# A change to a kernel

A Trainium2 kernel in raw Bass. Each change is traced through the code before it is run; then its result is given, and at the end why.

## The inputs

From the reference program:

~~~python
kernel_name = 'mk_decoder_postln_d1_seqx_r4_9bcf09'
~~~

The reference program's inputs, by name, type and shape:

~~~text
x: float32 [8, 256, 256]
ctx_1024: float32 [8, 120, 256]
L0_attn_Wq: float32 [4, 256, 256]
L0_attn_Wk: float32 [4, 256, 256]
L0_attn_Wv: float32 [4, 256, 256]
L0_attn_Wo: float32 [4, 256, 256]
L0_attn_bo: float32 [4, 256]
L0_attn_ln1_g: float32 [4, 256]
L0_attn_ln1_b: float32 [4, 256]
L0_attn_W1: float32 [4, 256, 1024]
L0_attn_b1: float32 [4, 1024]
L0_attn_W2: float32 [4, 1024, 256]
L0_attn_b2: float32 [4, 256]
L0_attn_ln2_g: float32 [4, 256]
L0_attn_ln2_b: float32 [4, 256]
L0_xattn_Wq: float32 [256, 1024]
L0_xattn_Wkv: float32 [256, 2048]
L0_xattn_Wout: float32 [1024, 256]
L0_xattn_bout: float32 [256]
L0_ffn_fc1_A: float32 [64, 256, 64]
L0_ffn_fc1_B: float32 [64, 64, 1024]
L0_ffn_fc2_A: float32 [64, 1024, 64]
L0_ffn_fc2_B: float32 [64, 64, 256]
L0_ffn_fc1_logits: float32 [64]
L0_ffn_fc2_logits: float32 [64]
~~~

## The kernel

This version passes the check below. Parts that the changes do not touch are left out, as marked.

~~~python
from contextlib import ExitStack
import concourse.bass as bass
from concourse import mybir
F32 = mybir.dt.float32
F32R = mybir.dt.float32r
BF16 = mybir.dt.bfloat16
I32 = mybir.dt.int32
ALU = mybir.AluOpType
ACT = mybir.ActivationFunctionType
AX_X = mybir.AxisListType.X
P = 128
B, T, D = 8, 256, 256
DC = D // P
DEPTH = 4
FF = 4 * D
# ... lines 16 to 19 left out
TILES = 4
TOK = TILES * P
ITEMS = B * T // TOK
# ... lines 23 to 31 left out
def build(nc, x_in, Wq, Wk, Wv, Wo, bo, ln1_g, ln1_b, W1, b1, W2, b2, ln2_g, ln2_b,
          ctx_in, Wkv, Wout, bout, fc1_A, fc1_B, fc2_A, fc2_B, fc1_logits, fc2_logits, out):
    with ExitStack() as ctx:
        def sb(name, shape, dt=F32):
            return ctx.enter_context(nc.sbuf_tensor(name, shape, dt))
        def sem(name):
            return ctx.enter_context(nc.semaphore(name))
        x = sb("x", [P, ITEMS * TILES, D])
        wa = sb("wa", [P, 2, DC, 768], F32R)
        wo = sb("wo", [P, 2, DC, D], F32R)
        w1 = sb("w1", [P, 2, DC, FF], F32R)
# ... lines 43 to 50 stand in the diff
        b1_rows = sb("b1_rows", [DEPTH * FC, P])
        slot_mark = sb("slot_mark", [P, 2])
        loaded_mark = sb("loaded_mark", [P, ITEMS * TILES])
        ident = sb("ident", [P, P])
# ... lines 55 to 59 left out
        xt = [sb("xt1", [P, 2, DC, TOK], F32R), sb("xt2", [P, 2, DC, TOK], F32R)]
        ht = sb("ht", [P, 2, FC, TOK], F32R)
        scratch = sb("scratch", [P, 9760])
        v8 = scratch[:, 0:1056].rearrange("p (t h e) -> p t h e", t=TILES, h=2 * NH)
        qk = scratch[:, 1056:2080].rearrange("p (t d) -> p t d", t=TILES)
        qexp = scratch[:, 2080:2592].rearrange("p (t d) -> p t d", t=TILES)
        qf = scratch[:, 2080:2592]
        kexp = scratch[:, 2592:3104].rearrange("p (t d) -> p t d", t=TILES)
        qnt = scratch[:, 3104:3616]
# ... lines 69 to 74 stand in the diff
        wvt = scratch[:, 2048:4096].rearrange("p (j i) -> p j i", j=FC)
        wout_raw = raw_a[:, :, :].rearrange("p c n -> p (c n)").rearrange("p (j n) -> p j n", j=FC)
        ctxt = raw_a[:, :, :].rearrange("p c (b t) -> p c b t", b=B)
        wv_raw = raw_f[:, :].rearrange("p (c n) -> p c n", c=DC)
        big_raw = scratch[:, 4096:8192].rearrange("p (r n) -> p r n", r=4)
        small_raw = raw_f[:, 1024:2048].rearrange("p (r n) -> p r n", r=4)
        ctx_mean = sb("ctx_mean", [P, DC, B])
        tstats, tmv = sb("tstats", [P, TILES, 6]), sb("tmv", [P, TILES, 2])
        tvar, trstd = sb("tvar", [P, TILES]), sb("trstd", [P, TILES])
        top = scratch[0:PRIMS, 8736:9760]
# ... lines 85 to 94 left out
        mv = [sb("mv1", [P, TILES, 2]), sb("mv2", [P, TILES, 2])]
        var = [sb("var1", [P, TILES]), sb("var2", [P, TILES])]
        rstd = [sb("rstd1", [P, TILES]), sb("rstd2", [P, TILES])]
# ... lines 98 to 103 left out
        wvo = ctxn[:, :, :, :].rearrange("p b t n -> p (b t n)")[:, 0:512].rearrange("p (c n) -> p c n", c=DC)
# ... lines 105 to 107 left out
        at = sb("at", [P, 2, DC, TOK], F32R)
        big = [[buf[:, i, :, :].rearrange("p c n -> p (c n)") for i in range(2)] for buf in (at, xt[0])]
        small = [[kt[:, i, D * r:D * r + D] for i in range(2)] for r in range(2)]
# ... lines 111 to 119 left out
        x_loaded = [sem(f"x_loaded{p}") for p in range(ITEMS)]
        raw_a_loaded, raw_w1_loaded, raw_w2_loaded = sem("raw_a_loaded"), sem("raw_w1_loaded"), sem("raw_w2_loaded")
        vec_a_loaded, vec_f_loaded, b1_loaded = sem("vec_a_loaded"), sem("vec_f_loaded"), sem("b1_loaded")
        const_step, const_ready, zero_ready = sem("const_step"), sem("const_ready"), sem("zero_ready")
        wa_hi, wa_ready, wo_hi, wo_ready = sem("wa_hi"), sem("wa_ready"), sem("wo_hi"), sem("wo_ready")
        w1_hi, w1_ready, w2_hi, w2_ready = sem("w1_hi"), sem("w1_ready"), sem("w2_hi"), sem("w2_ready")
        ln_stats = [sem("ln1_stats"), sem("ln2_stats")]
# ... lines 127 to 133 stand in the diff
        xt_hi = [sem("xt1_hi"), sem("xt2_hi")]
        xt_lo = [sem("xt1_lo"), sem("xt2_lo")]
        qk_psum, q_hi, k_hi, q_lo, k_lo = sem("qk_psum"), sem("q_hi"), sem("k_hi"), sem("q_lo"), sem("k_lo")
        tok_psum, tok_out = sem("tok_psum"), sem("tok_out")
        qmax_done, qsub_done, qexp_done, kexp_done = sem("qmax_done"), sem("qsub_done"), sem("qexp_done"), sem("kexp_done")
        qsum_done, qrec_done, qn_done, krelu_done, kf_done = (
            sem("qsum_done"), sem("qrec_done"), sem("qn_done"), sem("krelu_done"), sem("kf_done"))
        qnt_psum, qnt_out, ctx_psum, kcum_done, krec_done, ctxn_done, lin_psum, lin_hi, lin_lo = (
            sem("qnt_psum"), sem("qnt_out"), sem("ctx_psum"), sem("kcum_done"), sem("krec_done"),
            sem("ctxn_done"), sem("lin_psum"), sem("lin_hi"), sem("lin_lo"))
        s_psum, smax_done, nmax_done, exp_done = sem("s_psum"), sem("smax_done"), sem("nmax_done"), sem("exp_done")
        pt_psum, pt_out_act, pt_out_dve, pv_psum, prec_done, aloc_done = (
            sem("pt_psum"), sem("pt_out_act"), sem("pt_out_dve"), sem("pv_psum"), sem("prec_done"), sem("aloc_done"))
        al_psum, al_hi, al_lo, wo_psum, res1 = sem("al_psum"), sem("al_hi"), sem("al_lo"), sem("wo_psum"), sem("res1")
        h_psum, gelu_done, h_hi, h_lo, y_psum, res2 = (
            sem("h_psum"), sem("gelu_done"), sem("h_hi"), sem("h_lo"), sem("y_psum"), sem("res2"))
        top_wcol_psum = sem("top_wcol_psum")
        b1_turn = sem("b1_turn")
        stored, b1_psum, b1_ready = sem("stored"), sem("b1_psum"), sem("b1_ready")
        logits_loaded, top_const, top_step, top_exp, top_sum, top_w, top_idx, top_wcol, index_ready = (
            sem(n) for n in ("logits_loaded", "top_const", "top_step", "top_exp", "top_sum", "top_w", "top_idx",
                             "top_wcol", "index_ready"))
        x0_loaded, wv_loaded, wout_loaded, ctx_loaded, bout_loaded = (
            sem(n) for n in ("x0_loaded", "wv_loaded", "wout_loaded", "ctx_loaded", "bout_loaded"))
        big_loaded = [sem(f"big_loaded{r}") for r in range(4)]
        small_loaded = [sem(f"small_loaded{r}") for r in range(4)]
        t_sum, t_stats, t_mv, t_var, t_rstd, t_norm, t_bout = (
            sem(n) for n in ("t_sum", "t_stats", "t_mv", "t_var", "t_rstd", "t_norm", "t_bout"))
        wvt_psum, wvt_out, wvo_psum, wvo_out, ctxt_psum, ctxt_out, ctx_sum, ctxt_ready, cross_psum, cross_added = (
            sem(n) for n in ("wvt_psum", "wvt_out", "wvo_psum", "wvo_out", "ctxt_psum", "ctxt_out", "ctx_sum",
                             "ctxt_ready", "cross_psum", "cross_added"))
        at_psum, big_hi, big_lo, small_hi, small_lo, pair_done, comp_hi, comp_lo = (
            sem(n) for n in ("at_psum", "big_hi", "big_lo", "small_hi", "small_lo", "pair_done", "comp_hi", "comp_lo"))
        f_xt_psum, f_xt_hi, f_xt_lo, f_h_psum, f_gelu, f_h_hi, f_h_lo, f_y_psum, f_res = (
            sem(n) for n in ("f_xt_psum", "f_xt_hi", "f_xt_lo", "f_h_psum", "f_gelu", "f_h_hi", "f_h_lo", "f_y_psum",
# ... lines 169 to 171 left out
        def slot(p):
            return slice(TILES * p, TILES * p + TILES)
        def w1_part(k):
            c, s = k // 2, k % 2
            def dst(i):
                return w1[:, i, c, :].rearrange("q (m p) -> q p m", p=P)[:, 64 * s:64 * s + 64, :]
            return dst, A[:, k, :].rearrange("q (p m) -> q p m", m=FC)
# ... lines 179 to 182 left out
        def w2_part(k):
            def dst(i):
                return w2[:, i, 2 * k:2 * k + 2, :].rearrange("p m n -> p (m n)")
            return dst, A[:, k, :]
        def load_a(sp, l, first=False):
            if not first:
                sp.wait_ge(wo_ready, l)
            for i, (w, lo, hi, at_col) in enumerate((
                    (Wq, 0, P, 0), (Wk, 0, P, P), (Wv, 0, D, 2 * P), (Wq, P, D, 4 * P), (Wk, P, D, 5 * P),
                    (Wo, 0, D, 6 * P))):
                src = w[bass.ds(l, 1)].rearrange("a (c p) n -> p (a c) n", p=P)[:, :, lo:hi]
                sp.dma_start(raw_a[:, :, at_col:at_col + hi - lo], src).then_inc(raw_a_loaded, 16)
        def load_w1(sp, l, first=False):
            if not first:
                sp.wait_ge(w2_ready, l)
            sp.dma_start(raw_f[:, :].rearrange("p (c n) -> p c n", c=DC),
                         W1[bass.ds(l, 1)].rearrange("a (c p) n -> p (a c) n", p=P)).then_inc(raw_w1_loaded, 16)
        def load_w2(sp, l):
            sp.wait_ge(w1_ready, l + 1)
# ... lines 202 to 214 stand in the diff
            sp.dma_start(x[:, slot(0), :], x_in[0:2].rearrange("b (s p) d -> p (b s) d", p=P)).then_inc(x_loaded[0], 16)
            load_vec(sp, 0, 0)
            load_a(sp, 0, first=True)
            for p in range(1, ITEMS):
                sp.dma_start(x[:, slot(p), :],
                             x_in[2 * p:2 * p + 2].rearrange("b (s p) d -> p (b s) d", p=P)).then_inc(x_loaded[p], 16)
            sp.dma_start(b1_rows[:, :], b1.rearrange("l (m p) -> (l m) p", p=P)).then_inc(b1_loaded, 16)
            for f, lg in enumerate((fc1_logits, fc2_logits)):
                sp.dma_start(lrow[:, f, :], lg.rearrange("(a n) -> a n", a=1).broadcast_to([PRIMS, PRIMS])).then_inc(logits_loaded, 16)
                sp.dma_start(lcol[:, f:f + 1], lg.rearrange("(p o) -> p o", o=1)).then_inc(logits_loaded, 16)
            load_w1(sp, 0, first=True)
            load_vec(sp, 0, 1)
            load_w2(sp, 0)
            with sp.Fori(0, DEPTH - 1) as l:
                load_a(sp, l + 1)
                load_w1(sp, l + 1)
                load_vec(sp, l + 1, 0, 4 * l + 3)
                load_vec(sp, l + 1, 1, 4 * l + 3)
                load_w2(sp, l + 1)
# ... lines 234 to 240 stand in the diff
            sp.wait_ge(wo_psum, 16 * DEPTH)
            sp.dma_start(ctx_raw, ctx_in.rearrange("b t d -> t b d")).then_inc(ctx_loaded, 16)
            sp.wait_ge(wvt_psum, 4)
            sp.wait_ge(index_ready, 1)
            def load_pair(f, g, kk, r, peel):
# ... lines 246 to 248 left out
                for j in range(2):
                    k = sp.value_load(index[0:1, bass.ds(f * TOPK + 2 * kk + j, 1)], min_val=0, max_val=PRIMS - 1)
                    rows = slice(RANK * j, RANK * j + RANK)
                    if f == 0:
                        sp.dma_start(small_raw[:, r, :].rearrange("p (c n) -> p c n", c=DC)[:, :, rows],
                                     fc1_A[bass.ds(k, 1)].rearrange("a (c p) r -> p (a c) r", p=P)).then_inc(small_loaded[r], 16)
                        sp.dma_start(big_raw[rows, r, :],
                                     fc1_B[bass.ds(k, 1)].rearrange("a r n -> (a r) n")).then_inc(big_loaded[r], 16)
                    else:
                        sp.dma_start(big_raw[:, r, :].rearrange("p (m n) -> p m n", m=FC)[:, :, rows],
                                     fc2_A[bass.ds(k, 1)].rearrange("a (p m) r -> p (a m) r", p=P)).then_inc(big_loaded[r], 16)
                        sp.dma_start(small_raw[rows, r, :],
                                     fc2_B[bass.ds(k, 1)].rearrange("a r n -> (a r) n")).then_inc(small_loaded[r], 16)
            for r in range(4):
                if r == 2:
                    sp.wait_ge(xt_psum[1], 8 * DEPTH)
                load_pair(0, r, r, r, True)
            sp.wait_ge(wvo_psum, 2)
            sp.wait_ge(ctxt_psum, 4)
            sp.dma_start(x0, x_in.rearrange("b (s p) d -> p (b s) d", p=P)).then_inc(x0_loaded, 16)
            with sp.Fori(1, PAIRS // 4) as i:
                for r in range(4):
# ... lines 271 to 274 left out
            for p in range(ITEMS - 1):
                sp.wait_ge(t_norm, 2 * ITEMS + p + 1)
                sp.dma_start(out[2 * p:2 * p + 2].rearrange("b (s p) d -> p (b s) d", p=P), x[:, slot(p), :]).then_inc(stored, 16)
# ... lines 278 to 282 left out
        def split(pool, dst, src, hi_sem, ready, l):
            one = ones[:, :].broadcast_to([P, 2048]) if len(src.shape) == 2 else ones[:, :].rearrange(
                "p (a o) -> p a o", a=1).broadcast_to(list(src.shape))
            pool.tensor_tensor(dst[0], src, one, ALU.mult).then_inc(hi_sem, 1)
            pool.wait_ge(hi_sem, l + 1)
            pool.tensor_tensor(dst[1], src, dst[0].bitcast(F32), ALU.subtract).then_inc(ready, 1)
        def split_wa(pool, l, n=None):
            pool.wait_ge(raw_a_loaded, 96 * (l + 1))
            if n is not None:
                pool.wait_ge(tok_psum, 4 * n + 4)
            split(pool, [wa[:, i] for i in range(2)], raw_a[:, :, 0:768], wa_hi, wa_ready, l)
        def split_wo(pool, l, n=None):
            pool.wait_ge(raw_a_loaded, 96 * (l + 1))
            if n is not None:
                pool.wait_ge(wo_psum, 4 * n + 4)
            split(pool, [wo[:, i] for i in range(2)], raw_a[:, :, 768:1024], wo_hi, wo_ready, l)
        def split_w1(pool, l, n=None):
            pool.wait_ge(raw_w1_loaded, 16 * (l + 1))
            if n is not None:
                pool.wait_ge(h_psum, FC * n + FC)
            split(pool, [w1[:, i].rearrange("p c n -> p (c n)") for i in range(2)], raw_f[:, :], w1_hi, w1_ready, l)
        def split_w2(pool, l, n=None):
            pool.wait_ge(raw_w2_loaded, 16 * (l + 1))
            if n is not None:
                pool.wait_ge(y_psum, 4 * n + 4)
            split(pool, [w2[:, i].rearrange("p c n -> p (c n)") for i in range(2)], raw_f[:, :], w2_hi, w2_ready, l)
# ... lines 309 to 318 stand in the diff
            for h in range(NH):
                r = slice(E * h, E * h + E)
                last = pool.tensor_tensor(qm[r, 1, h, :], qf[r, :], qm[r, 0, h, :].bitcast(F32), ALU.subtract)
            last.then_inc(q_lo, 1)
            pool.wait_ge(q_lo, n + 1)
        def pool_h_lo(pool, n, m):
            pool.wait_ge(h_hi, FC * n + m + 1)
            pool.tensor_tensor(ht[:, 1, m, :], hf[:, m % 2, :], ht[:, 0, m, :].bitcast(F32),
                               ALU.subtract).then_inc(h_lo, 1)
        @block.gpsimd
        def _(pool):
# ... lines 330 to 359 left out
                               pattern=[[-1, PRIMS]], channel_multiplier=1).then_inc(top_const, 1)
            split_wa(pool, 0)
            pool.wait_ge(zero_ready, 1)
# ... lines 363 to 369 stand in the diff
                n = 4 * l + p + 1
# ... lines 371 to 384 stand in the diff
                if not mlp:
                    split_w2(pool, 0)
                if nxt:
# ... lines 388 to 390 left out
                    if not mlp:
# ... lines 392 to 397 left out
            step(0, -1, False, mlp=False)
            with pool.Fori(0, DEPTH - 1) as l:
                for p in range(ITEMS):
                    step(l, p, False)
            for p in range(ITEMS):
                step(DEPTH - 1, p, True)
# ... lines 404 to 408 left out
            for p in range(ITEMS):
                pool.wait_ge(res2, RES2_0 + 16 * (DEPTH - 1) + 4 * (p + 1))
                pool.tensor_tensor(x[:, slot(p), :], x[:, slot(p), :], x0[:, slot(p), :], ALU.add).then_inc(t_sum, 1)
            pool.wait_ge(bout_loaded, 16)
            for p in range(ITEMS):
                inverse_std(p)
                pool.wait_ge(t_norm, p + 1)
                pool.tensor_tensor(x[:, slot(p), :], x[:, slot(p), :],
                                   vec_a[:, 0:1, :].broadcast_to([P, TILES, D]), ALU.add).then_inc(t_bout, 1)
            for p in range(ITEMS):
                inverse_std(ITEMS + p)
            for p in range(ITEMS):
                for m in range(FC):
                    pool.wait_ge(f_h_hi, FC * p + m + 1)
                    pool.tensor_tensor(f_ht(p, 1, m), hf[:, m % 2, :], f_ht(p, 0, m).bitcast(F32),
                                       ALU.subtract).then_inc(f_h_lo, 1)
                if p:
# ... lines 426 to 432 stand in the diff
            dve.wait_ge(ln_stats[i], n + 1)
            dve.memset(carrier[:, 0:1], 0.0)
            for t in range(TILES):
                last = dve.bn_aggr(mv[i][:, t, :], stats[i][:, t, :])
# ... lines 437 to 462 stand in the diff
        def heads(ap):
            return ap.rearrange("p t (h e) -> p t h e", h=NH)
        def over_e(ap):
            return ap.rearrange("p t (h o) -> p t h o", o=1).broadcast_to([P, TILES, NH, E])
        def dve_features(dve, n):
# ... lines 468 to 472 left out
            dve.tensor_tensor(heads(qexp[:, :, :]), heads(q), over_e(qmax[:, :, :]), ALU.subtract).then_inc(qsub_done, 1)
        def dve_features2(dve, n):
# ... lines 475 to 478 left out
            dve.scalar_tensor_tensor(out=kexp[:, :, :], in0=kexp[:, :, :], scalar=1.0, in1=k,
                                     op0=ALU.min, op1=ALU.add).then_inc(kf_done, 1)
            dve.wait_ge(qexp_done, n + 1)
            dve.tensor_reduce(qsum[:, :, :], heads(qexp[:, :, :]), AX_X, ALU.add).then_inc(qsum_done, 1)
# ... lines 483 to 485 left out
            dve.tensor_tensor(heads(qexp[:, :, :]), heads(qexp[:, :, :]), over_e(qsum[:, :, :]),
                              ALU.mult).then_inc(qn_done, 1)
        def dve_ctx(dve, n, b):
            dve.wait_ge(ctx_psum, 2 * n + b + 1)
            ps = A[:, 1 - b, 0:3 * NH * HB].rearrange("p (j h e) -> p j h e", j=3, h=NH)
            dve.tensor_scalar(kcum[:, b, :], ps[:, :, 0, E], 1e-6, None, ALU.add).then_inc(kcum_done, 1)
# ... lines 492 to 494 left out
            for j in range(3):
                last = dve.scalar_tensor_tensor(
                    out=ctxn[:, b, j, :].rearrange("p (h e) -> p h e", h=NH), in0=ps[:, j, :, 0:E],
                    scalar=kcum[:, b, j:j + 1], in1=headmask[:, :, :], op0=ALU.mult, op1=ALU.mult)
# ... lines 499 to 501 left out
        def dve_lin_lo(dve, n):
            dve.wait_ge(lin_hi, n + 1)
            lo(dve, later_buckets(at[:, 1, 1, :]), later_buckets(A[:, 1, :]),
               later_buckets(at[:, 0, 1, :])).then_inc(lin_lo, 1)
        def dve_max(dve, n, b):
# ... lines 507 to 510 left out
            dve.tensor_scalar(smax[:, b, :, :], smax[:, b, :, :], -SCALE, None, ALU.mult).then_inc(nmax_done, 1)
# ... lines 512 to 515 left out
        def dve_aloc(dve, n, b):
# ... lines 517 to 520 left out
            dve.tensor_tensor(aloc[:, 2 * b:2 * b + 2, :].rearrange("p t (h e) -> p (t h) e", h=NH), ps[:, :, 0:E],
                              psum_r[:, :].rearrange("p (w o) -> p w o", o=1).broadcast_to([P, 8, E]),
                              ALU.mult).then_inc(aloc_done, 1)
        def dve_al_lo(dve, n):
            dve.wait_ge(al_hi, n + 1)
            lo(dve, at[:, 1, 0, :], A[:, 0, :], at[:, 0, 0, :]).then_inc(al_lo, 1)
        def dve_res1(dve, n, p):
            dve.wait_ge(biased[0], n + 1)
            for t in range(TILES):
                dve.wait_ge(wo_psum, 4 * n + t + 1)
                xs = x[:, TILES * p + t, :]
                dve.tensor_tensor(xs, A[:, (2, 3, 0, 1)[t], 0:D], xs, ALU.add).then_inc(res1, 1)
# ... lines 533 to 536 left out
        def dve_res2(dve, n, p, t):
# ... lines 538 to 541 left out
            dve.tensor_tensor(xs, F[:, t % 2, 0:D], xs, ALU.add).then_inc(res2, 1)
        @block.vector
        def _(dve):
            dve.memset(qm[:, :, :, :].bitcast(F32), 0.0)
            for i in range(2):
# ... lines 547 to 553 stand in the diff
                    dve.memset(loaded_mark[:, TILES * p + t:TILES * p + t + 1], 0.0).then_inc(res2, 1)
            def top_k():
                dve.wait_ge(logits_loaded, 64)
                dve.wait_ge(top_const, 5)
                dve.tensor_copy(places[:, :], places_i[:, :])
                dve.tensor_copy(own[:, :], own_i[:, :])
                for f in range(2):
                    dve.scalar_tensor_tensor(out=tie[:, f, :], in0=lrow[:, f, :], scalar=lcol[:, f:f + 1],
                                             in1=earlier[:, :], op0=ALU.is_equal, op1=ALU.mult)
                dve.tensor_reduce(lmax[:, :], lrow[:, :, :], AX_X, ALU.max).then_inc(top_step, 1)
                dve.wait_ge(top_step, 1)
                dve.tensor_scalar(lmax[:, :], lmax[:, :], -1.0, None, ALU.mult).then_inc(top_step, 1)
                for f in range(2):
                    last = dve.scalar_tensor_tensor(out=beats[:, f, :], in0=lrow[:, f, :], scalar=lcol[:, f:f + 1],
                                                    in1=tie[:, f, :], op0=ALU.is_gt, op1=ALU.add)
                last.then_inc(top_step, 1)
                dve.wait_ge(top_step, 3)
                dve.tensor_reduce(rank[:, :], beats[:, :, :], AX_X, ALU.add).then_inc(top_step, 1)
                dve.wait_ge(top_step, 4)
                dve.wait_ge(top_exp, 1)
                dve.scalar_tensor_tensor(out=lexp[:, :], in0=rank[:, :], scalar=TOPK - 0.5, in1=lexp[:, :],
                                         op0=ALU.is_lt, op1=ALU.mult).then_inc(top_step, 1)
# ... lines 576 to 581 left out
                dve.tensor_tensor(lw[:, :], lexp[:, :], lsum[:, :], ALU.mult).then_inc(top_step, 1)
                dve.wait_ge(top_step, 8)
                for f in range(2):
                    last = dve.tensor_scalar(lw_wide[:, f, :], ones64[:, :], lw[:, f:f + 1], None, ALU.mult)
                last.then_inc(top_w, 1)
                dve.wait_ge(top_idx, 1)
                dve.tensor_copy(index[:, :], F[0:1, 1, 64:64 + 2 * TOPK]).then_inc(index_ready, 1)
                dve.wait_ge(top_wcol_psum, 1)
                for j in range(2):
                    rows = slice(RANK * j, RANK * j + RANK)
# ... lines 592 to 598 stand in the diff
                last.then_inc(t_stats, 1)
            def norm_var(q, p, tiles=range(TILES)):
                dve.wait_ge(t_stats, q + 1)
                dve.memset(carrier[:, 0:1], 0.0)
# ... lines 603 to 606 left out
                dve.tensor_scalar(tvar[:, tiles[0]:tiles[-1] + 1], tmv[:, tiles[0]:tiles[-1] + 1, 1], EPS, None,
                                  ALU.add).then_inc(t_var, 1)
            def norm_scale(q, p, tiles=range(TILES)):
                dve.wait_ge(t_rstd, q + 1)
                for t in tiles:
                    xs = x[:, bass.ds(TILES * p + t, 1), :].rearrange("p a d -> p (a d)")
                    last = dve.tensor_scalar(xs, xs, tmv[:, t, 0:1], trstd[:, t:t + 1], ALU.subtract, ALU.mult)
# ... lines 614 to 618 left out
            def context():
                dve.wait_ge(wvo_psum, 2)
                for c in range(DC):
# ... lines 622 to 626 left out
                dve.tensor_reduce(ctx_mean[:, :, :], ctxt[:, :, :, 0:NKV], AX_X, ALU.add).then_inc(ctx_sum, 1)
                dve.wait_ge(ctx_sum, 1)
                for c in range(DC):
                    last = dve.tensor_scalar(ctxt[:, c, :, NKV:CB],
                                             ctx_mean[:, c, :].rearrange("p (b o) -> p b o", o=1).broadcast_to([P, B, CB - NKV]),
                                             1.0 / NKV, None, ALU.mult)
                last.then_inc(ctxt_ready, 1)
            def pair_lo(f, kk, j):
                g, r, raw = PAIRS * f + kk, j % 2, j % 4
                w = wcol[:, f, bass.ds(kk, 1)]
                bank = A[:, 4:6, :] if f == 0 or r else F[:, :, :]
                bank = bank.rearrange("p s n -> p (s n)")
                if f == 0:
                    dve.wait_ge(big_hi, g + 1)
                    dve.scalar_tensor_tensor(out=big[r][1], in0=big_raw[:, raw, :], scalar=w, in1=big[r][0].bitcast(F32),
                                             op0=ALU.mult, op1=ALU.subtract).then_inc(big_lo, 1)
                    dve.wait_ge(small_hi, g + 1)
                    lo(dve, small[r][1], A[:, 4 + r, 0:D], small[r][0]).then_inc(small_lo, 1)
                else:
                    dve.wait_ge(small_hi, g + 1)
                    dve.scalar_tensor_tensor(out=small[r][1], in0=small_raw[:, raw, :], scalar=w,
                                             in1=small[r][0].bitcast(F32), op0=ALU.mult, op1=ALU.subtract).then_inc(small_lo, 1)
                    dve.wait_ge(big_hi, g + 1)
                    for s in range(2):
                        half = slice(512 * s, 512 * s + 512)
                        last = lo(dve, big[r][1][:, half], bank[:, half], big[r][0][:, half])
                    last.then_inc(big_lo, 1)
            def pairs_lo(f, first, count, q, p):
                pair_lo(f, first, 2)
                norm_stats(q, p)
                pair_lo(f, first + 1, 3)
                norm_var(q, p)
                for j in range(2, count):
                    pair_lo(f, first + j, 2 + j)
                norm_scale(q, p)
            def composed(dst, src, k):
                dve.wait_ge(comp_hi, k + 1)
                lo(dve, dst(1), src, dst(0)).then_inc(comp_lo, 1)
            def step(l, p, last, mlp=True):
                n = 4 * l + p + 1
# ... lines 667 to 673 stand in the diff
                def y_add(t):
                    if mlp:
                        dve_res2(dve, n - 1, p, t)
                if attn:
# ... lines 678 to 684 stand in the diff
                    dve_features2(dve, n)
                    dve_max(dve, n, 0)
                h_hi(0, 1, 2, 3)
# ... lines 688 to 697 left out
                else:
                    pair_lo(0, 1, 1)
                if nxt:
# ... lines 701 to 707 stand in the diff
                    dve_pt(dve, n, 0)
                    dve_max(dve, n, 1)
                    dve_aloc(dve, n, 0)
                y_add(2)
# ... lines 712 to 724 stand in the diff
                for p in range(ITEMS):
                    step(l, p, False)
            for p in range(ITEMS):
                step(DEPTH - 1, p, True)
# ... lines 729 to 732 left out
            for u in range(2 * ITEMS):
# ... lines 734 to 739 left out
                dve.tensor_tensor(xs, A[:, CROSS_BANKS[u], :], xs, ALU.add).then_inc(cross_added, 1)
# ... lines 741 to 746 left out
            def f_xt_lo_part(p):
                for c in range(DC):
                    dve.wait_ge(f_xt_hi, 2 * p + c + 1)
                    xb = xt[(p + 1) % 2]
                    lo(dve, xb[:, 1, c, :], f_xt_bank(p, c), xb[:, 0, c, :]).then_inc(f_xt_lo, 1)
            def f_add(p, t):
                xs = x[:, TILES * p + t, :]
                dve.wait_ge(f_y_psum, TILES * p + t + 1)
                dve.tensor_tensor(xs, A[:, t, 0:D], xs, ALU.add).then_inc(f_res, 1)
# ... lines 756 to 772 left out
            for b in range(2):
                for t in (2 * b, 2 * b + 1):
                    f_add(ITEMS - 1, t)
                dve.wait_ge(f_res, TILES * (ITEMS - 1) + 2 * b + 2)
# ... lines 777 to 784 stand in the diff
        def act_qk_hi(act, n):
            for h in range(NH):
                r = slice(E * h, E * h + E)
                last = act.activation(qm[r, 0, h, :], A[r, 4, :], ACT.Copy)
            last.then_inc(q_hi, 1)
            act.wait_ge(qk_psum, 2 * n + 2)
            act.activation(kt[:, 0, :], A[:, 5, :], ACT.Copy).then_inc(k_hi, 1)
        def act_tok(act, n, t):
            act.wait_ge(tok_psum, 4 * n + t + 1)
            ps = A[:, (2, 3, 0, 1)[t], :]
            act.activation(v8[:, t, :, 0:E], ps[:, 0:2 * P].rearrange("p (h e) -> p h e", e=E), ACT.Copy)
            act.activation(qk[:, t, :], ps[:, 2 * P:4 * P], ACT.Copy).then_inc(tok_out, 1)
# ... lines 797 to 801 left out
        def act_qnt(act, n):
            act.wait_ge(qnt_psum, n + 1)
            act.activation(qnt[:, :], A[:, 0, :], ACT.Copy).then_inc(qnt_out, 1)
        def act_lin_hi(act, n):
            act.wait_ge(lin_psum, n + 1)
            act.activation(later_buckets(at[:, 0, 1, :]), later_buckets(A[:, 1, :]), ACT.Copy).then_inc(lin_hi, 1)
        def act_exp(act, n, b):
            act.wait_ge(nmax_done, 2 * n + b + 1)
            for h in range(NH):
                for w, (a, z) in enumerate(((0, P), (P, 3 * P))):
                    last = act.activation(prob[:, h, a:z], A[:, 2 + h, a:z], ACT.Exp, bias=smax[:, b, w, h:h + 1],
                                          scale=SCALE)
            last.then_inc(exp_done, 1)
        def act_pt(act, n, b):
            act.wait_ge(pt_psum, 6 * n + 3 * b + 1)
            act.activation(pt[:, 0, :], A[:, 0, :], ACT.Copy).then_inc(pt_out_act, 1)
        def act_al_hi(act, n):
            act.wait_ge(al_psum, n + 1)
            act.activation(at[:, 0, 0, :], A[:, 0, :], ACT.Copy).then_inc(al_hi, 1)
        def act_b1(act, l):
            act.activation(b1_now[:, :], b1c[:, bass.ds(l * FC, FC)], ACT.Copy).then_inc(b1_turn, 1)
            act.wait_ge(b1_turn, l + 1)
        def act_gelu(act, n, m, l):
            act.wait_ge(h_psum, FC * n + m + 1)
            act.wait_ge(h_lo, FC * n + m + 1)
            act.activation(hf[:, m % 2, :], F[:, m % 2, :], ACT.Gelu,
                           bias=b1_now[:, m:m + 1]).then_inc(gelu_done, 1)
        @block.scalar
        def _(act):
# ... lines 831 to 835 left out
            def pair_hi(f, kk, j, peel):
                g, r, raw = PAIRS * f + kk, j % 2, j % 4
                w = wcol[:, f, bass.ds(kk, 1)]
# ... lines 839 to 841 left out
                if not peel:
                    act.wait_ge(pair_done, g - 1)
                    act.activation(carrier[:, 1 + r:2 + r], ones[:, :], ACT.Copy)
                if f == 0:
                    act.activation(big[r][0], big_raw[:, raw, :], ACT.Copy, scale=w).then_inc(big_hi, 1)
                    act.wait_ge(at_psum, g + 1)
                    act.activation(small[r][0], A[:, 4 + r, 0:D], ACT.Copy).then_inc(small_hi, 1)
                else:
                    act.activation(small[r][0], small_raw[:, raw, :], ACT.Copy, scale=w).then_inc(small_hi, 1)
# ... lines 851 to 854 left out
            def step(l, p, last, mlp=True):
# ... lines 856 to 864 left out
                if not attn:
                    for k in range(4):
                        act.wait_ge(wvt_psum, k + 1)
                        act.activation(wvt[:, 2 * k:2 * k + 2, :].rearrange("p j i -> p (j i)"),
                                       A[:, WVT_BANKS[k], :], ACT.Copy).then_inc(wvt_out, 1)
# ... lines 870 to 873 left out
                else:
                    for c in range(DC):
                        act.wait_ge(wvo_psum, c + 1)
                        act.activation(wvo[:, c, :], A[:, 4 + c, 0:D], ACT.Copy).then_inc(wvo_out, 1)
# ... lines 878 to 906 left out
            act.activation(b1c[:, :], F[:, 0, 0:DEPTH * FC], ACT.Copy).then_inc(b1_ready, 1)
# ... lines 908 to 922 left out
            for k in range(4):
                dst, src = w1_part(k)
                act.activation(dst(0), src, ACT.Copy).then_inc(comp_hi, 1)
# ... lines 926 to 928 left out
            def f_xt_hi_part(p):
                for c in range(DC):
                    act.wait_ge(f_xt_psum, 2 * p + c + 1)
                    act.activation(xt[(p + 1) % 2][:, 0, c, :], f_xt_bank(p, c), ACT.Copy).then_inc(f_xt_hi, 1)
            f_xt_hi_part(0)
            act.wait_ge(pair_done, 2 * PAIRS)
            for k in range(4):
                dst, src = w2_part(k)
                act.activation(dst(0), src, ACT.Copy).then_inc(comp_hi, 1)
# ... lines 938 to 945 left out
        def pe_xt(pe, i, n):
            pe.wait_ge(ln_ready[i], n + 1)
            for c in range(DC):
                for t in range(TILES):
                    last = pe.transpose(xt_bank(i, c)[:, P * t:P * t + P], xh[i][:, t, P * c:P * c + P], ident[:, :])
                last.then_inc(xt_psum[i], 1)
# ... lines 952 to 956 left out
        def pe_qk(pe, n, l, i):
            if i == 0:
                pe.wait_ge(xt_lo[0], 2 * n + 2)
                pe.wait_ge(wa_ready, l + 1)
            product(pe, A[:, 4 + i, :], lambda a, c: wa[:, a, c, P * i:P * i + P],
                    lambda b, c: xt[0][:, b, c, :]).then_inc(qk_psum, 1)
# ... lines 963 to 1047 left out
        def pe_h(pe, n, m, l, first=False):
            if m == 0:
                pe.wait_ge(xt_lo[1], 2 * n + 2)
# ... lines 1051 to 1053 left out
            product(pe, F[:, m % 2, :], lambda a, c: w1[:, a, c, P * m:P * m + P],
                    lambda b, c: xt[1][:, b, c, :]).then_inc(h_psum, 1)
# ... lines 1056 to 1069 left out
        def _(pe):
# ... lines 1071 to 1089 left out
            def context():
                pe.wait_ge(wv_loaded, 16)
                pe.wait_ge(res1, 16 * DEPTH)
# ... lines 1093 to 1147 left out
            def compose(f):
# ... lines 1149 to 1154 left out
                if f == 0:
                    pe.wait_ge(res2, RES2_0 + 16 * DEPTH)
# ... lines 1157 to 1161 left out
            def step(l, p, last, mlp=True):
# ... lines 1163 to 1165 left out
                la = l + 1 if p == ITEMS - 1 else l
# ... lines 1167 to 1231 left out
            pe.transpose(F[:, 0, 0:DEPTH * FC], b1_rows[:, :], ident[0:DEPTH * FC, 0:DEPTH * FC]).then_inc(b1_psum, 1)
# ... lines 1233 to 1271 left out
            def f_h(p, m):
# ... lines 1273 to 1276 left out
                product(pe, F[:, m % 2, :], lambda a, c: w1[:, a, c, P * m:P * m + P],
                        lambda b, c: xt[(p + 1) % 2][:, b, c, :]).then_inc(f_h_psum, 1)
# ... lines 1279 to 1321 left out
~~~

## The check

Each version is built for the chip and then run in the instruction-level simulator with its race detector on. The run must end, and the outputs must be finite and agree with the reference within bounds. A version can fail by a data race, a semaphore race, a deadlock, NaN or inf, wrong values, a read of memory that it has not written, or a refusal by the build. The simulator fills memory that was never written with NaN and refuses most reads of bytes that still belong to an earlier tile. The race detector takes semaphore waits and drains, with what follows from them, as order. Queue order serves between TensorE's matmuls and transposes, except in the row-tile case below; on another engine it does not order a compute instruction's write after an earlier compute instruction's read, whatever the distance. It also counts as data races, when nothing orders them, two engines on one PSUM bank and 32-partition quadrant, reads included; two matmuls from different row tiles of one tiling mode into one bank and quadrant; and two Pool instructions in which different Q7 cores both read or both write the same 16 partitions, the cores being counted from each operand's start partition. A wait on an engine's compute instruction covers its earlier compute instructions. Most reads of SBUF or PSUM bytes last written under another tensor's name are refused, padding included.

## Change 1, to the kernel above

~~~diff
--- before.py
+++ after.py
@@ -43,8 +43,9 @@
         w2 = sb("w2", [P, 2, FC, D], F32R)
         raw_a = sb("raw_a", [P, DC, 1024])
         raw_f = sb("raw_f", [P, 2048])
-        vec_a = sb("vec_a", [P, 3, D])
-        vec_f = sb("vec_f", [P, 3, D])
+        vec_a = sb("vec_a", [P, 1, D])
+        vec_f = sb("vec_f", [P, 1, D])
+        gain = [sb("gain1", [P, 2, DC]), sb("gain2", [P, 2, DC])]
         b1c = sb("b1c", [P, DEPTH * FC])
         b1_now = sb("b1_now", [P, FC])
         carrier = sb("carrier", [P, 3])
@@ -69,6 +70,7 @@
         prob = scratch[:, 3616:5152].rearrange("p (h k) -> p h k", h=NH)
         pt = scratch[:, 5152:6688].rearrange("p (r k) -> p r k", r=3)
         xh = [scratch[:, a:a + 1024].rearrange("p (t d) -> p t d", t=TILES) for a in (6688, 7712)]
+        z = [scratch[:, a:a + 1024].rearrange("p (c t) -> p c t", c=DC) for a in (6688, 7712)]
         hf = scratch[:, 8736:9760].rearrange("p (s t) -> p s t", s=2)
         x0 = scratch[:, 0:4096].rearrange("p (t d) -> p t d", d=D)
         ctx_raw = scratch[0:NKV, 0:2048].rearrange("p (b n) -> p b n", b=B)
@@ -127,7 +129,7 @@
         ln_mv = [sem("ln1_mv"), sem("ln2_mv")]
         ln_var = [sem("ln1_var"), sem("ln2_var")]
         ln_rstd = [sem("ln1_rstd"), sem("ln2_rstd")]
-        ln_xhat = [sem("ln1_xhat"), sem("ln2_xhat")]
+        ln_z = [sem("ln1_z"), sem("ln2_z")]
         ln_ready = [sem("ln1_ready"), sem("ln2_ready")]
         biased = [sem("bo_added"), sem("b2_added")]
         xt_psum = [sem("xt1_psum"), sem("xt2_psum")]
@@ -202,13 +204,15 @@
             sp.dma_start(raw_f[:, :].rearrange("p (c n) -> p c n", c=FC),
                          W2[bass.ds(l, 1)].rearrange("a (c p) n -> p (a c) n", p=P)).then_inc(raw_w2_loaded, 16)
         def load_vec(sp, l, which, n=None):
-            dst, src, loaded = ((vec_a, (ln1_g, ln1_b, bo), vec_a_loaded), (vec_f, (ln2_g, ln2_b, b2), vec_f_loaded))[which]
+            dst, src, bias, loaded = ((vec_a, (ln1_g, ln1_b), bo, vec_a_loaded), (vec_f, (ln2_g, ln2_b), b2, vec_f_loaded))[which]
+            if n is not None:
+                sp.wait_ge(ln_z[which], DC * n + DC)
+            for i, s in enumerate(src):
+                sp.dma_start(gain[which][:, i, :], s[bass.ds(l, 1)].rearrange("a (c p) -> p (a c)", p=P),
+                             allow_slow_non_contiguous=True).then_inc(loaded, 16)
             if n is not None:
                 sp.wait_ge(biased[which], n + 1)
-                sp.wait_ge(ln_ready[which], n + 1)
-            for i, s in enumerate(src):
-                row = s[bass.ds(l, 1)]
-                sp.dma_start(dst[:, i, :], row.broadcast_to([P, D])).then_inc(loaded, 16)
+            sp.dma_start(dst[:, 0, :], bias[bass.ds(l, 1)].broadcast_to([P, D])).then_inc(loaded, 16)
         block = ctx.enter_context(nc.Block())
         @block.sync
         def _(sp):
@@ -234,7 +238,6 @@
             sp.wait_ge(wo_ready, DEPTH)
             sp.dma_start(wout_raw, Wout.rearrange("(j p) n -> p j n", p=P)).then_inc(wout_loaded, 16)
             sp.wait_ge(biased[0], 4 * DEPTH)
-            sp.wait_ge(ln_ready[0], 4 * DEPTH)
             sp.dma_start(vec_a[:, 0, :], bout.rearrange("(a n) -> a n", a=1).broadcast_to([P, D])).then_inc(bout_loaded, 16)
             sp.wait_ge(w2_ready, DEPTH)
             sp.dma_start(wv_raw, Wkv.rearrange("(c p) n -> p c n", p=P)[:, :, 1024:2048]).then_inc(wv_loaded, 16)
@@ -309,10 +312,11 @@
         def pool_rstd(pool, i, n):
             pool.wait_ge(ln_var[i], n + 1)
             pool.tensor_tensor(rstd[i][:, :], var[i][:, :], minus_half[:, :], ALU.pow).then_inc(ln_rstd[i], 1)
-        def pool_bias(pool, i, n, p):
-            vec = (vec_a, vec_f)[i]
+        def pool_bias(pool, i, n, p, l):
+            vec, loaded = ((vec_a, vec_a_loaded), (vec_f, vec_f_loaded))[i]
             pool.wait_ge(ln_ready[i], n + 1)
-            pool.tensor_tensor(x[:, slot(p), :], x[:, slot(p), :], vec[:, 2:3, :].broadcast_to([P, TILES, D]),
+            pool.wait_ge(loaded, 48 * (l + 1))
+            pool.tensor_tensor(x[:, slot(p), :], x[:, slot(p), :], vec[:, 0:1, :].broadcast_to([P, TILES, D]),
                                ALU.add).then_inc(biased[i], 1)
         def pool_q_lo(pool, n):
             pool.wait_ge(q_hi, n + 1)
@@ -363,7 +367,7 @@
             pool.wait_ge(top_const, 5)
             pool.wait_ge(wa_ready, 1)
             pool_q_lo(pool, 0)
-            pool_bias(pool, 0, 0, 0)
+            pool_bias(pool, 0, 0, 0, 0)
             split_wo(pool, 0)
             split_w1(pool, 0)
             def step(l, p, last, mlp=True):
@@ -371,14 +375,14 @@
                 attn = not (last and p == ITEMS - 1)
                 nxt = not (last and p >= ITEMS - 2)
                 if mlp:
-                    pool_bias(pool, 1, n - 1, p)
+                    pool_bias(pool, 1, n - 1, p, l)
                     for m in range(FC):
                         pool_h_lo(pool, n - 1, m)
                 if p == ITEMS - 2 and not last:
                     split_wa(pool, l + 1, n)
                 if nxt:
                     pool_rstd(pool, 0, n + 1)
-                    pool_bias(pool, 0, n + 1, (p + 2) % ITEMS)
+                    pool_bias(pool, 0, n + 1, (p + 2) % ITEMS, l + 1 if p >= ITEMS - 2 else (0 if not mlp else l))
                 if p == ITEMS - 1 and not last:
                     split_wo(pool, l + 1, n - 1)
                     split_w1(pool, l + 1, n - 1)
@@ -426,7 +430,8 @@
                     inverse_std(2 * ITEMS + p - 1)
             for b in range(2):
                 inverse_std(3 * ITEMS - 1 + b, slice(2 * b, 2 * b + 2))
-        def ln(dve, i, n, p, l):
+        first = 0
+        def ln(dve, i, n, p):
             for t in range(TILES):
                 last = dve.bn_stats(stats[i][:, t, :], x[:, TILES * p + t, :])
             last.then_inc(ln_stats[i], 1)
@@ -437,26 +442,26 @@
             last.then_inc(ln_mv[i], 1)
             dve.wait_ge(ln_mv[i], n + 1)
             dve.tensor_scalar(var[i][:, :], mv[i][:, :, 1], EPS, None, ALU.add).then_inc(ln_var[i], 1)
-            vec, loaded = ((vec_a, vec_a_loaded), (vec_f, vec_f_loaded))[i]
-            dve.wait_ge(loaded, 48 * (l + 1))
+            dve.wait_ge(ln_rstd[i], n + 1)
+            if n is not first:
+                dve.wait_ge(xt_lo[i], DC * n)
             for t in range(TILES):
-                last = dve.scalar_tensor_tensor(out=xh[i][:, t, :], in0=x[:, TILES * p + t, :], scalar=mv[i][:, t, 0:1],
-                                                in1=vec[:, 0, :], op0=ALU.subtract, op1=ALU.mult)
-            last.then_inc(ln_xhat[i], 1)
-            dve.wait_ge(ln_rstd[i], n + 1)
-            dve.wait_ge(ln_xhat[i], n + 1)
-            for t in range(TILES):
-                last = dve.scalar_tensor_tensor(out=xh[i][:, t, :], in0=xh[i][:, t, :], scalar=rstd[i][:, t:t + 1],
-                                                in1=vec[:, 1, :], op0=ALU.mult, op1=ALU.add)
+                last = dve.tensor_scalar(xh[i][:, t, :], x[:, TILES * p + t, :], mv[i][:, t, 0:1], rstd[i][:, t:t + 1],
+                                         ALU.subtract, ALU.mult)
             last.then_inc(ln_ready[i], 1)
         def lo(dve, dst, src, hi):
             return dve.tensor_tensor(dst, src, hi.bitcast(F32), ALU.subtract)
         def xt_bank(i, c):
             return (A[:, 2 + c, :], F[:, c, :])[i]
-        def dve_xt_lo(dve, i, n):
+        def dve_xt(dve, i, n, l):
+            dve.wait_ge((vec_a_loaded, vec_f_loaded)[i], 48 * (l + 1))
+            dve.wait_ge(xt_psum[i], DC * n + DC)
             for c in range(DC):
-                dve.wait_ge(xt_hi[i], 2 * n + c + 1)
-                lo(dve, xt[i][:, 1, c, :], xt_bank(i, c), xt[i][:, 0, c, :]).then_inc(xt_lo[i], 1)
+                dve.tensor_scalar(z[i][:, c, :], xt_bank(i, c), gain[i][:, 0, c:c + 1], gain[i][:, 1, c:c + 1],
+                                  ALU.mult, ALU.add).then_inc(ln_z[i], 1)
+            for c in range(DC):
+                dve.wait_ge(xt_hi[i], DC * n + c + 1)
+                lo(dve, xt[i][:, 1, c, :], z[i][:, c, :], xt[i][:, 0, c, :]).then_inc(xt_lo[i], 1)
         def dve_k_lo(dve, n):
             dve.wait_ge(k_hi, n + 1)
             lo(dve, kt[:, 1, :], A[:, 5, :], kt[:, 0, :]).then_inc(k_lo, 1)
@@ -547,7 +552,7 @@
                 last = dve.memset(at[:, i, 1, :].bitcast(F32), 0.0)
             last.then_inc(zero_ready, 1)
             dve.wait_ge(x_loaded[0], 16)
-            ln(dve, 0, 0, 0, 0)
+            ln(dve, 0, 0, 0)
             for p in range(ITEMS):
                 dve.wait_ge(x_loaded[p], 16)
                 for t in range(TILES):
@@ -592,7 +597,7 @@
                     last = dve.tensor_copy(wcol[rows, :, :], F[rows, 1, 128 + 32 * j:160 + 32 * j].rearrange(
                         "p (f k) -> p f k", f=2))
                 last.then_inc(top_wcol, 1)
-            dve_xt_lo(dve, 0, 0)
+            dve_xt(dve, 0, 0, 0)
             def norm_stats(q, p, tiles=range(TILES)):
                 for t in tiles:
                     last = dve.bn_stats(tstats[:, t, :], x[:, bass.ds(TILES * p + t, 1), :].rearrange("p a d -> p (a d)"))
@@ -667,7 +672,6 @@
                 pa = (p + 1) % ITEMS
                 attn = not (last and p == ITEMS - 1)
                 nxt = not (last and p >= ITEMS - 2)
-                la = l + 1 if p == ITEMS - 1 else l
                 def h_hi(*chunks):
                     for m in chunks if mlp else ():
                         dve_h_hi(dve, n - 1, m)
@@ -678,7 +682,7 @@
                     dve_k_lo(dve, n)
                     dve_features(dve, n)
                 if mlp:
-                    dve_xt_lo(dve, 1, n - 1)
+                    dve_xt(dve, 1, n - 1, l)
                 if not attn:
                     context()
                 if attn:
@@ -701,7 +705,7 @@
                     if not mlp:
                         dve.wait_ge(x_loaded[1], 16)
                     dve.wait_ge(res2, 4 * (n + 1) + 4)
-                    ln(dve, 0, n + 1, (pa + 1) % ITEMS, l + 1 if p >= ITEMS - 2 else l)
+                    ln(dve, 0, n + 1, (pa + 1) % ITEMS)
                 y_add(0)
                 y_add(1)
                 if attn:
@@ -712,13 +716,13 @@
                 if attn:
                     dve_pt(dve, n, 1)
                 if nxt:
-                    dve_xt_lo(dve, 0, n + 1)
+                    dve_xt(dve, 0, n + 1, l + 1 if p >= ITEMS - 2 else (0 if not mlp else l))
                 y_add(3)
                 if attn:
                     dve_aloc(dve, n, 1)
                     dve_al_lo(dve, n)
                     dve_res1(dve, n, pa)
-                    ln(dve, 1, n, pa, la)
+                    ln(dve, 1, n, pa)
             step(0, -1, False, mlp=False)
             top_k()
             with dve.Fori(0, DEPTH - 1) as l:
@@ -777,8 +781,8 @@
                 norm(3 * ITEMS - 1 + b, ITEMS - 1, range(2 * b, 2 * b + 2))
         def act_xt_hi(act, i, n):
             for c in range(DC):
-                act.wait_ge(xt_psum[i], 2 * n + c + 1)
-                act.activation(xt[i][:, 0, c, :], xt_bank(i, c), ACT.Copy).then_inc(xt_hi[i], 1)
+                act.wait_ge(ln_z[i], DC * n + c + 1)
+                act.activation(xt[i][:, 0, c, :], z[i][:, c, :], ACT.Copy).then_inc(xt_hi[i], 1)
         def act_q_copy(act, n):
             act.wait_ge(qk_psum, 2 * n + 1)
             act.activation(qf, A[:, 4, :], ACT.Copy)
~~~

### Trace

1. Hunks in order.
 - `vec_a`, `vec_f` shrink to `[P, 1, D]`; new `gain[i]` is `[P, 2, DC]`.
 - `z[i]` is a second view of `scratch`, at 6688:7712 and 7712:8736, the bytes of `xh[i]`.
 - `ln_xhat` goes and `ln_z` comes.
 - `load_vec` sends two gain DMAs after an `ln_z` wait and one bias DMA after a `biased` wait. The `ln_ready[0]` wait before `bout` goes.
 - `pool_bias` takes `l`, waits for the load and reads row 0.
 - `ln` uses one `tensor_scalar` and waits on `xt_lo`.
 - `dve_xt` replaces `dve_xt_lo`: PSUM to `z`, then `lo` from `z`.
 - DVE call sites change, and `act_xt_hi` reads `z` after `ln_z`.

2. Space and operands. The vectors shrink by 4096 bytes per partition and the gains add 32, so space is no concern. `z[i][:, c, :]` is 512 fp32, which matches one bank of `xt_bank`. The DVE op has one PSUM tensor input, two fp32 `[P, 1]` scalars and an fp32 SBUF output, which is legal. The gain source "a (c p) -> p (a c)" gives `[128, 2]`, matching `gain[which][:, i, :]`. Channel 128c+p sits in partition p, column c, and the transpose of `xh[:, t, P*c:P*c+P]` puts it there too.

3. Arithmetic. (x − mean)·rstd is transposed, then multiplied by g and increased by b per partition. This equals the old normalisation. Both halves of the split now come from `z`, so the hi/lo sum stays consistent.

4. Does `z` overwrite `xh` while TensorE reads it? `dve.wait_ge(xt_psum[i], DC * n + DC)` covers both chunks of all four transposes. At n=0 it waits for 2, at n=7 for 16, at n=15 for 32. All of `xh` has been read by then.

5. Does the next `ln` overwrite `z` too early? For ln1 with index n+1, the wait is `xt_lo[0]` ≥ 2(n+1); the preceding `dve_xt` of index n leaves exactly that. For ln2 index n the wait is 2n, and `dve_xt(dve, 1, n - 1, l)` in the same step supplies it. ScalarE's read comes before `xt_hi`, which DVE waits on before `lo`. For literal index 0 the wait is skipped, and there is nothing earlier to protect.

6. Loads and layers. One layer gives 3 DMAs × 16 = 48. Layer 1 attention gains wait for `ln_z[0]` ≥ 2·3+2 = 8, which follows both scalar reads of index 3. The bias row waits for `biased[0]` ≥ 4. Index 4 is first used at p=2 with layer l+1, and both `pool_bias` and `dve_xt` then need 96. Index 3 is handled at p=1, so the reload does not wait on its own consumer. For ln2, index 3 is served in step (0, 3), and index 4 in step (1, 0) needs 96. In the peeled step both give layer 0.

7. Can layer l+1 increments satisfy a Pool wait for 48(l+1)? DVE already saw 48(l+1) before giving the `ln_z` that SP waits on. The full earlier count is therefore present before any new increment, and the Pool wait cannot be met by a partial mixture.

8. Could the new ScalarE dependence on DVE form a cycle? `act_xt_hi` now needs DVE to reach `dve_xt`, which stands behind `dve_k_lo` and `dve_features`. ScalarE's order at 856-864 and 878-906 is left out, so this cannot be decided from the print.

9. PSUM release. `pe_qk` and `pe_h` wait `xt_lo[...]` ≥ 2n+2, and `xt_lo` follows the DVE bank read. The printed consumers are ordered after the read.

10. Removed `ln_ready[0]` before `bout`. The bias DMA now overwrites only row 0 of `vec_a`, whose reader is `pool_bias`; `biased[0]` ≥ 16 covers all of its uses. The affine values no longer live there.

11. Who else writes scratch 6688:8736? `big_raw` is `scratch[:, 4096:8192]` in four rows of 1024. Row 2 is 6144:7168 and row 3 is 7168:8192. Row 2 touches `z[0]` at 6688:7168. Row 3 touches `z[0]` at 7168:7712 and `z[1]` at 7712:8192.

12. What guards the DMA into these rows? SP has `if r == 2: sp.wait_ge(xt_psum[1], 8 * DEPTH)`, that is 32, then `load_pair(0, r, r, r, True)`. In the old kernel the final user of `xh[1]` was the transpose of index 15, whose second chunk brings `xt_psum[1]` to 32, so the guard was exact.

13. With the change, the same value 32 releases DVE at `dve.wait_ge(xt_psum[i], DC * n + DC)` in `dve_xt(dve, 1, 15, 3)`, step (3, 3). DVE then writes `z[1]` at 7712:8736, ScalarE reads it after `ln_z[1]` 31 and 32, and DVE reads it in `lo`. SP passes on the same count and sends fc1_B rows into 7168:8192. The column overlap is 7712:8192, and the DMA's rows j=0 and j=1 cover partitions that `z[1]` also uses.

14. Does another SP wait order them? `wo_psum` ≥ 64 ends before this MLP part. `wvt_psum` ≥ 4 comes from TensorE, whose printed context waits are `wv_loaded` and `res1`, neither depending on `z[1]` of index 15. `index_ready` is early. `load_vec` covers layers up to 3 only, so its last `ln_z[1]` wait is 2·11+2 = 24, not 32. `wvo_psum` and `ctxt_psum` waits come after the four peeled loads. Lines 246-248 and 1093-1147 are left out; nothing printed there gives `xt_lo[1]` ≥ 32.

15. And `z[0]` against rows 2 and 3? Index 15 of ln1 is processed in step (3, 1), and its `xt_lo[0]` feeds the last attention products, upstream of `wo_psum` 64. That overlap is ordered.

16. Forecast: the counts, layer indices and transposed affine hold up. The unprotected place is the late reuse of `scratch[:, 7712:8192]`: a DMA released by `xt_psum[1]` ≥ 32 competes with DVE's `z[1]` write and with the ScalarE and DVE reads. The missing order does not depend on timing, so the race detector should report a data race, ahead of any wrong numbers. A hang from the unprinted ScalarE order is the lesser possibility.

Verdict before the run: it fails with a data race (chance of passing: 8 in 100).

### Result

The version failed with a data race.

~~~text
RaceCondition: Single-core race (core 0)
WRITE(scratch) without proper synchronization with prior op READ(scratch) which is DVE instruction #1401, but this WRITE is only synchronized with DVE instructions through #1398. The current op is SDMA packets on HWDGE queue of SP (qSPDynamicHW) engines 0,1,2,3,4,5,6,7,8,9,10,11,12,13,14,15 (#82 on engine 0).
Prior Instruction I-2799 : DVE TensorTensor wait:S[xt2_hi]>=31 out=[dt.float32r@xt2_set+1024:[[2048, 128], [1, 512]]] in=[dt.float32@scratch_set+7712:[[9760, 128], [1, 512]], dt.float32@xt2_set:[[2048, 128], [1, 512]]] op=AluOpType.subtract  update:S[xt2_lo]++1
Current Instruction I-277 :  SP DMACopy out=[dt.float32@scratch_set+7168:[[9760, 64], [1, 1024]], R64[SP_bcreg0_lo:SP_bcreg0_hi]] in=[dt.float32@in_L0_ffn_fc1_B_dram_set:R[SP_tmp_275][[1024, 64], [1, 1024]], R64[SP_bcreg0_lo:SP_bcreg0_hi]] queue=qSPDynamicHW mode=Copy oob_is_err=True cce_op=AluOpType.bypass single_packet=False ant_dge_precooked=False  update:S[big_loaded3]+=16
~~~

## Trying a fix

Step 13 found this fault. DVE #1401, I-2799, is index 15's first `lo`: it waits `xt2_hi` ≥ 31 and reads `scratch` from 7712. The SP DMA I-277, into row 3 at 7168 and signalling `big_loaded3`, is ordered only through DVE #1398.

~~~diff
--- before.py
+++ after.py
@@ -265,5 +265,5 @@
             for r in range(4):
                 if r == 2:
-                    sp.wait_ge(xt_psum[1], 8 * DEPTH)
+                    sp.wait_ge(xt_lo[1], 8 * DEPTH)
                 load_pair(0, r, r, r, True)
             sp.wait_ge(wvo_psum, 2)
~~~

`xt_lo[1]` gets two increments for each of 16 indices, so 32 is its final count. It follows both `lo` reads, which follow ScalarE's two reads through `xt_hi[1]`. DVE reaches it before `context()` and its pair work, so a cycle through rows 2 and 3 is unlikely. The remaining risk is a later fault in left-out lines that this race hid. Chance of passing: 88 in 100.

The patched version passed the check.

The pass confirms that `xt_lo[1]` at 32 supplies the missing order and that the new wait closes no cycle; the patched version was not run on a chip. The patch cures the fault and keeps the whole change. It orders slightly more than the fault needs: row 2, 6144:7168, does not touch `z[1]`, yet its load now also waits for the last `lo`. Keeping the old wait at `r == 2` and adding the new one at `r == 3` would hold only row 3 for it; that was not run.

## Why change 1 failed

The rule, from the check and the message, is that a DMA's overwrite must be ordered, by a wait or a drain or by what follows from them, after the compute instructions' last write and last read of the same bytes. Before the change, `lo` read PSUM and the last reader of `xh[1]` was the transpose, so the old guard was exact.

A chip has the same gap: the Trainium skill's overview calls unsynchronised access to one memory a real hazard, and no semaphore holds this DMA until the last read of `z[1]` is done. Whether the bytes land early enough to spoil a result was not run.

The trace in hindsight. The forecast was right. Step 13 decided it, with steps 11 and 12. Step 8, left open on left-out ScalarE lines, is settled for the simulator: the patched version keeps that order and does not hang. Step 14 rested partly on left-out lines, and the message bears it out. Step 15's view that `z[0]` is ordered is not tested alone by the pass, since the new wait also covers DVE's earlier reads of `z[0]`; in the failing run row 2's load, issued before row 3's, was not the one reported.

To carry over. When a buffer whose last reader was a TensorE transpose is reused for the result computed from it, recheck each later overwrite of those bytes: a wait on the transpose's count alone no longer covers the write of the result or its last reader.
